# Rework of the start-up phase: packed conditioning scalars, fewer boundary DMAs, first four stencil tiles split over GpSimd, ScalarE and VectorE in borrowed buffers, weight folding one step earlier

A Trainium2 kernel in raw Bass, reviewed for correctness before it was run.

## The reference

~~~python
import numpy as np
import jax
import jax.numpy as jnp
def _softmax(x, axis=-1):
    return jax.nn.softmax(x, axis=axis)
def _gelu(x):
    return jax.nn.gelu(x, approximate=True)
def _silu(x):
    return jax.nn.silu(x)
def _sigmoid(x):
    return jax.nn.sigmoid(x)
def _layernorm(x, axis=-1, eps=1e-05):
    m = jnp.mean(x, axis=axis, keepdims=True)
    v = jnp.var(x, axis=axis, keepdims=True)
    return (x - m) / jnp.sqrt(v + eps)
def _scatter_add(tgt, idx, src, axis=0):
    return tgt.at[idx].add(src)
def _segment_sum(src, seg, n):
    return jax.ops.segment_sum(src, seg, n)
kernel_name = 'mk_adaln_ffn_d1_seqx_r2_a35757'
def setup_inputs(seed: int=0):
    np.random.seed(seed)
    _w = jnp.asarray
    def _rec_inputs():
        import jax
        import jax.numpy as jnp
        _rk = jax.random.key(seed)
        x = 0.5 + 0.2887 * jax.random.normal(jax.random.fold_in(_rk, 1), (8, 1024, 512), jnp.float32)
        _lenS = 1024 - jax.random.randint(jax.random.fold_in(_rk, 7), (8,), 0, max(1, 1024 // 4) + 1, jnp.int32)
        _lenS2 = 1024 - jax.random.randint(jax.random.fold_in(_rk, 8), (8,), 0, max(1, 1024 // 4) + 1, jnp.int32)
        condB_zX = jax.random.uniform(jax.random.fold_in(_rk, 11), (8,), jnp.float32, 0.0, 0.983423)
        condB_zY = jax.random.uniform(jax.random.fold_in(_rk, 12), (8,), jnp.float32, 0.0, 0.979075)
        condB_zR = jax.random.uniform(jax.random.fold_in(_rk, 13), (8,), jnp.float32, 0.0, 0.9968)
        return (x, condB_zX, condB_zY, condB_zR)
    x, condB_zX, condB_zY, condB_zR = _rec_inputs()
    def _L0_cond_setup():
        import jax, jax.numpy as jnp
        import numpy as np
        key = jax.random.key(seed)
        k1, k2, k3, k4 = jax.random.split(key, 4)
        B, H, W = (64, 512, 512)
        return {'y': jax.random.uniform(k1, (B, H, W), dtype=jnp.float32), 'zX': jax.random.uniform(k2, (B, 1), dtype=jnp.float32), 'zY': jax.random.uniform(k3, (B, 1), dtype=jnp.float32), 'zR': jax.random.uniform(k4, (B, 1), dtype=jnp.float32), 'dx': 1, 'dy': 1}
    _L0_cond_all = _L0_cond_setup()
    _L0_cond_in = {k: v for k, v in _L0_cond_all.items() if k in ()}
    del _L0_cond_all
    def _L0_ffn_setup():
        import jax, jax.numpy as jnp
        import numpy as np
        LORA_DIM = 16
        LORA_TOKEN_INDEX = 1
        B, S, D, H = (4, 1024, 512, 2048)
        key = jax.random.key(seed)
        ks = jax.random.split(key, 6)
        x = jax.random.normal(ks[0], (B, S, D), dtype=jnp.float32)
        W1 = jax.random.normal(ks[1], (H, D), dtype=jnp.float32) * 0.02
        b1 = jnp.zeros((H,), dtype=jnp.float32)
        W2 = jax.random.normal(ks[2], (D, H), dtype=jnp.float32) * 0.02
        b2 = jnp.zeros((D,), dtype=jnp.float32)
        scale = jnp.asarray(0.001, dtype=jnp.float32)
        return {'x': x, 'W1': W1, 'b1': b1, 'W2': W2, 'b2': b2, 'scale': scale}
    _L0_ffn_all = _L0_ffn_setup()
    _L0_ffn_in = {k: v for k, v in _L0_ffn_all.items() if k in ('W1', 'b1', 'W2', 'b2', 'scale')}
    del _L0_ffn_all
    return {'x': x, 'condB_zX': condB_zX, 'condB_zY': condB_zY, 'condB_zR': condB_zR, 'L0_ffn_W1': _L0_ffn_in['W1'], 'L0_ffn_b1': _L0_ffn_in['b1'], 'L0_ffn_W2': _L0_ffn_in['W2'], 'L0_ffn_b2': _L0_ffn_in['b2'], 'L0_ffn_scale': _L0_ffn_in['scale']}
def reference(x, condB_zX, condB_zY, condB_zR, L0_ffn_W1, L0_ffn_b1, L0_ffn_W2, L0_ffn_b2, L0_ffn_scale):
    import jax
    import jax.numpy as jnp
    def _L0_cond_ref(y, zX, zY, zR, dx, dy):
        import jax, jax.numpy as jnp
        import numpy as np
        yp_x = jnp.pad(y, ((0, 0), (0, 0), (1, 1)), mode='reflect')
        lap_x = (yp_x[:, :, :-2] - 2.0 * y + yp_x[:, :, 2:]) / (dx * dx)
        yp_y = jnp.pad(y, ((0, 0), (1, 1), (0, 0)), mode='reflect')
        lap_y = (yp_y[:, :-2, :] - 2.0 * y + yp_y[:, 2:, :]) / (dy * dy)
        du_dt = zX[:, :, None] * lap_x + zY[:, :, None] * lap_y + zR[:, :, None] * y * (1.0 - y)
        return du_dt
    def _L0_ffn_ref(x, W1, b1, W2, b2, scale):
        import jax, jax.numpy as jnp
        import numpy as np
        LORA_DIM = 16
        LORA_TOKEN_INDEX = 1
        B, S, D, H = (4, 1024, 512, 2048)
        Bx, Sx, Dx = x.shape
        Hx = W1.shape[0]
        lt = jax.lax.dynamic_slice_in_dim(x, LORA_TOKEN_INDEX, LORA_DIM, axis=1)
        even = lt[:, ::2, :]
        odd = lt[:, 1::2, :]
        m1 = (even[:, :4, :, None] * odd[:, :4, None, :]).reshape(Bx, Hx, Dx)
        m2 = (even[:, 4:, :, None] * odd[:, 4:, None, :]).reshape(Bx, Dx, Hx)
        h = jnp.einsum('bsd,hd->bsh', x, W1) + scale * jnp.einsum('bsd,bhd->bsh', x, m1) + b1
        h = jax.nn.gelu(h, approximate=False)
        out = jnp.einsum('bsh,oh->bso', h, W2) + scale * jnp.einsum('bsh,boh->bso', h, m2) + b2
        return out
    x = x + _L0_ffn_ref(_L0_cond_ref(x, condB_zX[:, None], condB_zY[:, None], condB_zR[:, None], 1, 1), L0_ffn_W1, L0_ffn_b1, L0_ffn_W2, L0_ffn_b2, L0_ffn_scale)
    return x
_drawn_inputs = setup_inputs
def setup_inputs(seed=0):
    import zlib
    import numpy as np
    out = dict(_drawn_inputs(seed))
    spreads = {'L0_ffn_b1': (0.0, 0.1), 'L0_ffn_b2': (0.0, 0.1)}
    factors = {'condB_zR': 3.461}
    for name, (base, spread) in spreads.items():
        noise = np.random.default_rng([zlib.crc32(name.encode()), seed]).standard_normal(out[name].shape)
        drawn = base * np.exp(spread * noise) if base else spread * noise
        out[name] = jnp.asarray(drawn.astype(out[name].dtype))
    for name, factor in factors.items():
        out[name] = (out[name] * factor).astype(out[name].dtype)
    return out
~~~

## The kernel before

This version passed the check below.

~~~python
import concourse.bass as bass
from concourse import mybir
from contextlib import ExitStack
def adaln_ffn_kernel(nc: bass.Bass, xT, x, zX, zY, zR, w1, b1, w2, b2, scale, out):
    f32 = mybir.dt.float32
    f32r = mybir.dt.float32r
    ALU = mybir.AluOpType
    ACT = mybir.ActivationFunctionType
    B, S, D = 8, 1024, 512
    NH = 2 * B
    NK = 16
    G = NH * NK
    NP = 8
    NST = 3
    DRAM_EP = nc.dram_tensor("ep_scratch", (B * 8, D), f32, kind="Internal").ap()
    def w_step(n):
        b, k = divmod(n, NK)
        return k - 2 if b == 0 else 16 * (2 * b - 1) + 2 + int(1.75 * k)
    def p_step(m):
        H, n = divmod(m, NP)
        return -1 if H == 0 else 16 * (H - 1) + 1 + int(1.7 * n)
    def sc_step(b):
        return -1 if b == 0 else 16 * (2 * b - 2) + 6
    ctx = ExitStack()
    with ctx:
        def sb(name, shape, dt=f32):
            return ctx.enter_context(nc.sbuf_tensor(name, shape, dt))
        def sem(name):
            return ctx.enter_context(nc.semaphore(name))
        Wh = sb("Wh", [128, NK, 1024], f32r)
        Wl = sb("Wl", [128, NK, 1024], f32r)
        yh = sb("yh", [128, 2, 4, 512], f32r)
        yl = sb("yl", [128, 2, 4, 512], f32r)
        gh = sb("gh", [128, 2, 512], f32r)
        gl = sb("gl", [128, 2, 512], f32r)
        stg = sb("stg", [128, NST, 1024])
        EB = sb("EB", [128, 2, 1024])
        xr = sb("xr", [128, 4, 512])
        b2t = sb("b2t", [128, 512])
        X = sb("X", [128, 2, 6, 130])
        T = sb("T", [128, 2, 4, 64])
        XS = sb("XS", [128, 6, 18])
        SC = sb("SC", [128, 2, 4, 8])
        b1t = sb("b1t", [128, NK])
        zt = sb("zt", [128, 5, B])
        zn = sb("zn", [64, 6])
        po = [ctx.enter_context(nc.psum_tensor(f"po{t}", [128, 512], f32)) for t in range(4)]
        ph = [ctx.enter_context(nc.psum_tensor(f"ph{t}", [128, 512], f32)) for t in range(4)]
        s_l1 = sem("s_l1")
        s_l2 = sem("s_l2")
        s_o = sem("s_o")
        s_ge = sem("s_ge")
        s_gh = sem("s_gh")
        s_gl = sem("s_gl")
        s_st = sem("s_st")
        s_wh = sem("s_wh")
        s_wl = sem("s_wl")
        s_af = sem("s_af")
        s_y = sem("s_y")
        s_yh = sem("s_yh")
        s_yl = sem("s_yl")
        s_ev = sem("s_ev")
        s_xb = sem("s_xb")
        s_sc = sem("s_sc")
        s_v = sem("s_v")
        s_ep = sem("s_ep")
        d_c = sem("d_c")
        d_zn = sem("d_zn")
        d_b2 = sem("d_b2")
        d_N = sem("d_N")
        d_ep = sem("d_ep")
        d_xs = sem("d_xs")
        d_st = [sem(f"d_st{i}") for i in range(NST)]
        d_eb = [sem(f"d_eb{i}") for i in range(2)]
        d_X = [sem(f"d_X{i}") for i in range(2)]
        d_xr = [sem(f"d_xr{i}") for i in range(4)]
        d_out = [sem(f"d_out{i}") for i in range(4)]
        N = xr[0:64, 0:3, :]
        nW = xr[0:64, 3, :]
        nA = EB[0:64, 1, 0:512]
        nB = EB[0:64, 1, 512:1024]
        block = ctx.enter_context(nc.Block())
        queue = []
        def at(step, fn):
            queue.append((step, len(queue), fn))
        def rows(dst, b, t0, n, s):
            def src(p0, np_, d0, nd):
                return bass.AP(xT.tensor, (b * D + d0) * S + t0, [[4 * S, np_], [S, nd], [1, n]])
            return [(dst[1:127, :, :], src(1, 126, 3, 6)),
                    (dst[0:1, 1:6, :], src(0, 1, 0, 5)), (dst[0:1, 0:1, :], src(0, 1, 1, 1)),
                    (dst[127:128, 0:5, :], src(127, 1, 507, 5)), (dst[127:128, 5:6, :], src(127, 1, 510, 1))]
        def load_X(i):
            def fn(e):
                H, tile = divmod(i, 4)
                b, t0 = H // 2, (H % 2) * 512 + 128 * tile
                if i >= 2:
                    e.wait_ge(s_y, 2 * (i - 2) + 2)
                lo = 1 if t0 == 0 else 0
                hi = 129 if t0 + 128 == S else 130
                for dst, src in rows(X[:, i % 2, :, lo:hi], b, t0 - 1 + lo, hi - lo, None):
                    e.dma_start(dst, src).then_inc(d_X[i % 2], 16)
            at(-5 if i < 2 else p_step(2 * (i - 2) + 1) + 0.7, fn)
        def load_XS(b):
            def fn(e):
                if b:
                    e.wait_ge(s_sc, b)
                for dst, src in rows(XS[:, :, :], b, 0, 18, None):
                    e.dma_start(dst, src).then_inc(d_xs, 16)
            at(-8 if b == 0 else sc_step(b - 1) + 1.5, fn)
        def load_stg(n):
            def fn(e):
                k = n % NK
                if n >= NST:
                    e.wait_ge(s_wl, n - NST + 1)
                e.dma_start(stg[:, n % NST, 0:512], w1[k]).then_inc(d_st[n % NST], 16)
                e.dma_start(stg[:, n % NST, 512:1024], w2[k]).then_inc(d_st[n % NST], 16)
            at(-6 if n < NST else w_step(n - NST) + 2, fn)
        def load_EB(v):
            def fn(e):
                b, j = divmod(v, 4)
                if v == 0:
                    e.wait_ge(d_ep, 16)
                if v >= 2:
                    e.wait_ge(s_st, 4 * (v - 2) + 4)
                r = 8 * b
                e.dma_start(EB[:, v % 2, 0:512], DRAM_EP[r + j:r + j + 1, :].broadcast_to([128, 512]))\
                 .then_inc(d_eb[v % 2], 16)
                e.dma_start(EB[:, v % 2, 512:1024].rearrange("p (i q) -> p i q", i=4),
                            bass.AP(DRAM_EP.tensor, (r + 4) * D + j * 128, [[0, 128], [D, 4], [1, 128]]))\
                 .then_inc(d_eb[v % 2], 16)
            at(-3 if v < 2 else w_step(4 * (v - 2) + 3) + 1, fn)
        def load_xr(H):
            def fn(e):
                b, t0 = H // 2, (H % 2) * 512
                for t in range(4):
                    if H == 0:
                        e.wait_ge(d_ep, 16)
                    else:
                        e.wait_ge(d_out[t], 16 * H)
                    e.dma_start(xr[:, t, :], x[b, t0 + 128 * t:t0 + 128 * (t + 1), :]).then_inc(d_xr[t], 16)
            at(2 if H == 0 else 16 * H + 4, fn)
        def store(H):
            def fn(e):
                b, t0 = H // 2, (H % 2) * 512
                for t in range(4):
                    e.wait_ge(s_ev, 4 * H + t + 1)
                    e.dma_start(out[b, t0 + 128 * t:t0 + 128 * (t + 1), :], xr[:, t, :]).then_inc(d_out[t], 16)
            at(16 * (H + 1) + 1, fn)
        def load_first(e):
            for b in range(B):
                e.dma_start(N[8 * b:8 * b + 8, :, :].rearrange("p a d -> p (a d)"),
                            bass.AP(x.tensor, b * S * D, [[2 * D, 8], [1, 3 * D]])).then_inc(d_N, 16)
            for i, z in enumerate((zX, zY, zR)):
                e.dma_start(zn[:, i:i + 1], bass.AP(z.tensor, 0, [[1, 8], [0, 8], [1, 1]])).then_inc(d_zn, 16)
            e.dma_start(zn[:, 5:6], bass.AP(scale.tensor, 0, [[0, 64], [1, 1]])).then_inc(d_zn, 16)
            for i, z in enumerate((zX, zY, zR)):
                e.dma_start(zt[:, i, :], bass.AP(z.tensor, 0, [[0, 128], [1, 8]])).then_inc(d_c, 16)
            e.dma_start(b1t[:, :].rearrange("p (j c) -> p j c", j=4),
                        b1.rearrange("(j p c) -> p j c", j=4, c=4)).then_inc(d_c, 16)
            e.dma_start(b2t[:, :], bass.AP(b2.tensor, 0, [[0, 128], [1, 512]])).then_inc(d_b2, 16)
        at(-10, load_first)
        def store_ep(e):
            e.wait_ge(s_ep, 1)
            e.dma_start(DRAM_EP[:, :], N[:, 0, :]).then_inc(d_ep, 16)
        at(-4, store_ep)
        for i in range(4 * NH):
            load_X(i)
        for b in range(B):
            load_XS(b)
        for n in range(B * NK):
            load_stg(n)
        for v in range(4 * B):
            load_EB(v)
        for H in range(NH):
            load_xr(H)
            store(H)
        queue.sort(key=lambda q: q[:2])
        @block.sync
        def _(e):
            for _, _, fn in queue:
                fn(e)
            for t in range(4):
                e.wait_ge(d_out[t], 16 * NH)
        w_at, w_after, p_at, p_after, sc_at = {}, {}, {}, {}, {}
        for n in range(B * NK):
            if w_step(n) >= 0:
                w_at.setdefault(w_step(n), []).append(n)
            w_after.setdefault(max(w_step(n) + 1, 0), []).append(n)
        for m in range(NP, NP * NH):
            p_at.setdefault(p_step(m), []).append(m)
            p_after.setdefault(p_step(m) + 1, []).append(m)
        for b in range(1, B):
            sc_at.setdefault(sc_step(b), []).append(b)
        last = G + 1
        @block.gpsimd
        def _(e):
            e.wait_ge(d_b2, 16)
            for H in range(NH):
                for t in range(4):
                    e.wait_ge(d_xr[t], 16 * (H + 1))
                    e.tensor_tensor(xr[:, t, :], xr[:, t, :], b2t[:, :], ALU.add).then_inc(s_xb, 1)
        @block.tensor
        def _(e):
            def l1(g):
                H, k = divmod(g, NK)
                b, h = divmod(H, 2)
                if k == 0:
                    e.wait_ge(s_yl, NP * (H + 1))
                if h == 0:
                    e.wait_ge(s_wl, NK * b + k + 1)
                if g >= 4:
                    e.wait_ge(s_gl, g - 3)
                for c in range(4):
                    wc = slice(128 * c, 128 * c + 128)
                    e.matmul(ph[g % 4][:, :], Wh[:, k, wc], yh[:, h, c, :], start=(c == 0), stop=False)
                    e.matmul(ph[g % 4][:, :], Wh[:, k, wc], yl[:, h, c, :], start=False, stop=False)
                    mm = e.matmul(ph[g % 4][:, :], Wl[:, k, wc], yh[:, h, c, :], start=False, stop=(c == 3))
                mm.then_inc(s_l1, 1)
            def l2(g):
                H, k = divmod(g, NK)
                e.wait_ge(s_gl, g + 1)
                for t in range(4):
                    if k == 0 and H > 0:
                        e.wait_ge(s_ev, 4 * (H - 1) + t + 1)
                    st = slice(128 * t, 128 * t + 128)
                    e.matmul(po[t][:, :], gh[:, g % 2, st], Wh[:, k, 512:1024], start=(k == 0), stop=False)
                    e.matmul(po[t][:, :], gh[:, g % 2, st], Wl[:, k, 512:1024], start=False, stop=False)
                    mm = e.matmul(po[t][:, :], gl[:, g % 2, st], Wh[:, k, 512:1024], start=False, stop=(k == NK - 1))
                    if k == NK - 1:
                        mm.then_inc(s_o, 1)
                        if t == 3:
                            mm = None
                if mm is not None:
                    mm.then_inc(s_l2, 1)
            for g in range(G + 1):
                if g < G:
                    l1(g)
                if g > 0:
                    l2(g - 1)
        def l2_done(e, g):
            H, k = divmod(g, NK)
            if k == NK - 1:
                e.wait_ge(s_o, 4 * (H + 1))
            else:
                e.wait_ge(s_l2, (NK - 1) * H + k + 1)
        @block.scalar
        def _(e):
            def affine(m):
                H, n = divmod(m, NP)
                tile = 4 * H + n // 2
                e.wait_ge(d_X[tile % 2], 80 * (tile // 2 + 1))
                if m:
                    e.wait_ge(s_yl, m)
                o = 1 + 64 * (n % 2)
                e.activation(T[:, 0, :, :], X[:, tile % 2, 1:5, o:o + 64], ACT.Identity,
                             bias=zt[:, 4, H // 2:H // 2 + 1], scale=zt[:, 3, H // 2:H // 2 + 1]).then_inc(s_af, 1)
            def yhi(m):
                H, n = divmod(m, NP)
                e.wait_ge(s_y, m + 1)
                if n == 0 and H >= 2:
                    e.wait_ge(s_l1, NK * (H - 1))
                e.activation(yh[:, H % 2, :, 64 * n:64 * n + 64], T[:, 0, :, :], ACT.Copy).then_inc(s_yh, 1)
            def whi(n):
                b, k = divmod(n, NK)
                e.wait_ge(s_st, n + 1)
                if b:
                    l2_done(e, NK * (2 * b - 1) + k)
                e.activation(Wh[:, k, :], stg[:, n % NST, :], ACT.Copy).then_inc(s_wh, 1)
            e.wait_ge(d_c, 64)
            e.wait_ge(s_v, 4)
            for m in range(NP):
                affine(m)
                if m == 0:
                    whi(0)
                yhi(m)
            for g in range(last):
                if g < G:
                    e.wait_ge(s_l1, g + 1)
                    e.activation(ph[g % 4][:, :], ph[g % 4][:, :], ACT.Gelu,
                                 bias=b1t[:, g % NK:g % NK + 1]).then_inc(s_ge, 1)
                    e.wait_ge(s_ge, g + 1)
                    if g >= 2:
                        l2_done(e, g - 2)
                    e.activation(gh[:, g % 2, :], ph[g % 4][:, :], ACT.Copy).then_inc(s_gh, 1)
                for n in w_after.get(g, []):
                    if n:
                        whi(n)
                for m in p_after.get(g, []):
                    yhi(m)
                for m in p_at.get(g, []):
                    affine(m)
        @block.vector
        def _(e):
            links = [0]
            def link(ins):
                links[0] += 1
                ins.then_inc(s_v, 1)
            def linked():
                e.wait_ge(s_v, links[0])
            def fold(n):
                b, k = divmod(n, NK)
                j, c = divmod(k, 4)
                v = 4 * b + j
                e.wait_ge(d_st[n % NST], 32 * (n // NST + 1))
                if c == 0:
                    e.wait_ge(d_eb[v % 2], 32 * (v // 2 + 1))
                if k == 0:
                    e.wait_ge(s_sc, b + 1)
                for cd in range(4):
                    sl = slice(128 * cd, 128 * cd + 128)
                    e.scalar_tensor_tensor(stg[:, n % NST, sl], EB[:, v % 2, 128 * c:128 * c + 128],
                                           SC[:, b % 2, cd, j:j + 1], stg[:, n % NST, sl], ALU.mult, ALU.add)
                for i in range(4):
                    sl = slice(512 + 128 * i, 640 + 128 * i)
                    op = e.scalar_tensor_tensor(stg[:, n % NST, sl], EB[:, v % 2, sl],
                                                SC[:, b % 2, c, 4 + i:5 + i], stg[:, n % NST, sl], ALU.mult, ALU.add)
                op.then_inc(s_st, 1)
            def wlo(n):
                e.wait_ge(s_wh, n + 1)
                k = n % NK
                e.tensor_tensor(Wl[:, k, :], stg[:, n % NST, :], Wh[:, k, :].bitcast(f32), ALU.subtract)\
                 .then_inc(s_wl, 1)
            def piece(m):
                H, n = divmod(m, NP)
                b, h = divmod(H, 2)
                tile = 4 * H + n // 2
                x_ = X[:, tile % 2, :, :]
                e.wait_ge(d_X[tile % 2], 80 * (tile // 2 + 1))
                if h == 0 and n == 0:
                    link(e.tensor_copy(x_[:, :, 0:1], x_[:, :, 2:3]))
                if h == 1 and n == 6:
                    link(e.tensor_copy(x_[:, :, 129:130], x_[:, :, 127:128]))
                o = 1 + 64 * (n % 2)
                if m:
                    e.wait_ge(s_y, m)
                link(e.tensor_tensor(T[:, 1, :, :], x_[:, 0:4, o:o + 64], x_[:, 2:6, o:o + 64], ALU.add))
                e.wait_ge(s_af, m + 1)
                link(e.tensor_tensor(T[:, 0, :, :], T[:, 0, :, :], x_[:, 1:5, o:o + 64], ALU.mult))
                linked()
                link(e.scalar_tensor_tensor(T[:, 0, :, :], T[:, 1, :, :], zt[:, 0, b:b + 1], T[:, 0, :, :],
                                            ALU.mult, ALU.add))
                linked()
                link(e.tensor_tensor(T[:, 1, :, :], x_[:, 1:5, o - 1:o + 63], x_[:, 1:5, o + 1:o + 65], ALU.add))
                linked()
                e.scalar_tensor_tensor(T[:, 0, :, :], T[:, 1, :, :], zt[:, 1, b:b + 1], T[:, 0, :, :],
                                       ALU.mult, ALU.add).then_inc(s_y, 1)
            def ylo(m):
                H, n = divmod(m, NP)
                e.wait_ge(s_yh, m + 1)
                sl = slice(64 * n, 64 * n + 64)
                e.tensor_tensor(yl[:, H % 2, :, sl], T[:, 0, :, :], yh[:, H % 2, :, sl].bitcast(f32), ALU.subtract)\
                 .then_inc(s_yl, 1)
            def scalars(b):
                e.wait_ge(d_xs, 80 * (b + 1))
                if b >= 2:
                    e.wait_ge(s_st, NK * (b - 1))
                cen = XS[:, 1:5, 2:17:2]
                o = SC[:, b % 2, :, :]
                tb = T[:, 1, :, 0:8]
                link(e.tensor_scalar(o, cen, zt[:, 3, b:b + 1], zt[:, 4, b:b + 1], ALU.mult, ALU.add))
                link(e.tensor_tensor(tb, XS[:, 0:4, 2:17:2], XS[:, 2:6, 2:17:2], ALU.add))
                linked()
                link(e.tensor_tensor(o, o, cen, ALU.mult))
                linked()
                link(e.scalar_tensor_tensor(o, tb, zt[:, 0, b:b + 1], o, ALU.mult, ALU.add))
                linked()
                link(e.tensor_tensor(tb, XS[:, 1:5, 1:16:2], XS[:, 1:5, 3:18:2], ALU.add))
                linked()
                e.scalar_tensor_tensor(o, tb, zt[:, 1, b:b + 1], o, ALU.mult, ALU.add).then_inc(s_sc, 1)
                e.wait_ge(s_sc, b + 1)
            def glo(g):
                e.wait_ge(s_gh, g + 1)
                e.tensor_tensor(gl[:, g % 2, :], ph[g % 4][:, :], gh[:, g % 2, :].bitcast(f32), ALU.subtract)\
                 .then_inc(s_gl, 1)
            def evac(H):
                for t in range(4):
                    e.wait_ge(s_o, 4 * H + t + 1)
                    e.wait_ge(s_xb, 4 * H + t + 1)
                    e.tensor_tensor(xr[:, t, :], po[t][:, :], xr[:, t, :], ALU.add).then_inc(s_ev, 1)
            def coefficients(z, w):
                link(e.tensor_scalar(z[3], z[2], -1.0, None, ALU.mult))
                link(e.tensor_tensor(z[4], z[0], z[1], ALU.add))
                linked()
                link(e.tensor_scalar(z[4], z[4], -2.0, None, ALU.mult))
                linked()
                link(e.tensor_tensor(z[4], z[4], z[2], ALU.add))
                linked()
            e.wait_ge(d_c, 64)
            coefficients([zt[:, i, :] for i in range(5)], B)
            e.wait_ge(d_zn, 64)
            coefficients([zn[:, i:i + 1] for i in range(5)], 1)
            e.wait_ge(d_N, 16 * B)
            link(e.tensor_tensor(nA, N[:, 0, :], N[:, 2, :], ALU.add))
            link(e.tensor_tensor(nB[:, 1:511], N[:, 1, 0:510], N[:, 1, 2:512], ALU.add))
            link(e.tensor_scalar(nB[:, 0:1], N[:, 1, 1:2], 2.0, None, ALU.mult))
            link(e.tensor_scalar(nB[:, 511:512], N[:, 1, 510:511], 2.0, None, ALU.mult))
            link(e.tensor_scalar(nW, N[:, 1, :], zn[:, 3:4], zn[:, 4:5], ALU.mult, ALU.add))
            linked()
            link(e.tensor_tensor(nW, nW, N[:, 1, :], ALU.mult))
            linked()
            link(e.scalar_tensor_tensor(nW, nB, zn[:, 0:1], nW, ALU.mult, ALU.add))
            linked()
            link(e.scalar_tensor_tensor(nW, nA, zn[:, 1:2], nW, ALU.mult, ALU.add))
            linked()
            e.tensor_scalar(N[:, 0, :].rearrange("p (c q) -> p c q", c=4),
                            nW.rearrange("p (q c) -> p c q", c=4), zn[:, 5:6], None, ALU.mult).then_inc(s_ep, 1)
            scalars(0)
            piece(0)
            fold(0)
            ylo(0)
            wlo(0)
            for m in range(1, NP):
                piece(m)
                ylo(m)
            fold(1)
            for g in range(last):
                if g < G:
                    glo(g)
                if g % NK == 0 and g > 0:
                    evac(g // NK - 1)
                for n in w_after.get(g, []):
                    if n:
                        wlo(n)
                for m in p_after.get(g, []):
                    ylo(m)
                for b in sc_at.get(g, []):
                    scalars(b)
                for n in w_at.get(g, []):
                    fold(n)
                for m in p_at.get(g, []):
                    piece(m)
_INS = ["xT", "x", "zX", "zY", "zR", "w1", "b1", "w2", "b2", "scale"]
def kernel(x, condB_zX, condB_zY, condB_zR, L0_ffn_W1, L0_ffn_b1, L0_ffn_W2, L0_ffn_b2, L0_ffn_scale):
    import numpy as _np
    import concourse.bacc as _bacc
    from concourse import mybir as _mybir
    from concourse.bass_utils import run_bass_kernel_spmd as _run
    x = _np.asarray(x)
    w1 = _np.asarray(L0_ffn_W1).reshape(4, 128, 4, 128, 4).transpose(0, 2, 3, 4, 1).reshape(16, 128, 512)
    w2 = _np.asarray(L0_ffn_W2).reshape(512, 4, 128, 4).transpose(1, 3, 2, 0).reshape(16, 128, 512)
    data = {
        "xT": x.transpose(0, 2, 1), "x": x, "zX": condB_zX, "zY": condB_zY, "zR": condB_zR,
        "w1": w1, "b1": L0_ffn_b1, "w2": w2, "b2": L0_ffn_b2, "scale": _np.asarray(L0_ffn_scale).reshape(1),
    }
    nc = _bacc.Bacc("TRN2", target_bir_lowering=False, num_devices=1)
    arrays, args = {}, []
    for name in _INS:
        a = _np.ascontiguousarray(data[name])
        arrays[f"in_{name}_dram"] = a
        args.append(nc.dram_tensor(f"in_{name}_dram", a.shape, _mybir.dt.from_np(a.dtype), kind="ExternalInput").ap())
    args.append(nc.dram_tensor("out_0_dram", (8, 1024, 512), _mybir.dt.float32, kind="ExternalOutput").ap())
    adaln_ffn_kernel(nc, *args)
    r = _run(nc, [arrays], core_ids=[0])
    return r.results[0]["out_0_dram"]
~~~

## The change

The change shortens the time before the first matmul. The three conditioning vectors arrive as one packed tensor, the halo loads shrink from five DMAs to three, and the first 512 tokens are processed as four 128-token tiles. GpSimd computes the neighbour sums, ScalarE the affine term and VectorE the combination. Scratch for these tiles is borrowed from `T`, `b2t`, `stg` and `xr` before their normal use, and weight folding starts one step earlier so that the first layer is fed sooner.

~~~diff
--- before.py
+++ after.py
@@ -1,8 +1,8 @@
 import concourse.bass as bass
 from concourse import mybir
 from contextlib import ExitStack
-def adaln_ffn_kernel(nc: bass.Bass, xT, x, zX, zY, zR, w1, b1, w2, b2, scale, out):
+def adaln_ffn_kernel(nc: bass.Bass, xT, x, z, w1, b1, w2, b2, scale, out):
     f32 = mybir.dt.float32
     f32r = mybir.dt.float32r
     ALU = mybir.AluOpType
     ACT = mybir.ActivationFunctionType
@@ -14,9 +14,9 @@
     NST = 3
     DRAM_EP = nc.dram_tensor("ep_scratch", (B * 8, D), f32, kind="Internal").ap()
     def w_step(n):
         b, k = divmod(n, NK)
-        return k - 2 if b == 0 else 16 * (2 * b - 1) + 2 + int(1.75 * k)
+        return k - 3 if b == 0 else 16 * (2 * b - 1) + 2 + int(1.75 * k)
     def p_step(m):
         H, n = divmod(m, NP)
         return -1 if H == 0 else 16 * (H - 1) + 1 + int(1.7 * n)
     def sc_step(b):
@@ -41,9 +41,12 @@
         T = sb("T", [128, 2, 4, 64])
         XS = sb("XS", [128, 6, 18])
         SC = sb("SC", [128, 2, 4, 8])
         b1t = sb("b1t", [128, NK])
-        zt = sb("zt", [128, 5, B])
+        scr = sb("scr", [128, 4, 8])
+        junk = sb("junk", [128, 1])
+        zt = sb("zt", [128, B, 3])
+        zc = sb("zc", [128, 2, B])
         zn = sb("zn", [64, 6])
         po = [ctx.enter_context(nc.psum_tensor(f"po{t}", [128, 512], f32)) for t in range(4)]
         ph = [ctx.enter_context(nc.psum_tensor(f"ph{t}", [128, 512], f32)) for t in range(4)]
         s_l1 = sem("s_l1")
@@ -63,8 +66,12 @@
         s_xb = sem("s_xb")
         s_sc = sem("s_sc")
         s_v = sem("s_v")
         s_ep = sem("s_ep")
+        s_na = sem("s_na")
+        s_nw = sem("s_nw")
+        s_ab = sem("s_ab")
+        d_b1 = sem("d_b1")
         d_c = sem("d_c")
         d_zn = sem("d_zn")
         d_b2 = sem("d_b2")
         d_N = sem("d_N")
@@ -78,44 +85,55 @@
         N = xr[0:64, 0:3, :]
         nW = xr[0:64, 3, :]
         nA = EB[0:64, 1, 0:512]
         nB = EB[0:64, 1, 512:1024]
+        def first_tile(i):
+            t4 = lambda a: a.rearrange("p (c s) -> p c s", c=4)
+            if i in (0, 2):
+                t = (T[:, :, :, :].rearrange("p a c s -> p (a c s)"), stg[:, 2, 0:512], stg[:, 2, 512:1024])
+            elif i == 1:
+                t = (b2t[:, :], stg[:, 1, 0:512], stg[:, 1, 512:1024])
+            else:
+                t = (xr[:, 0, :], xr[:, 1, :], xr[:, 2, :])
+            return X[:, i % 2, :, :], [t4(a) for a in t]
         block = ctx.enter_context(nc.Block())
         queue = []
         def at(step, fn):
             queue.append((step, len(queue), fn))
-        def rows(dst, b, t0, n, s):
-            def src(p0, np_, d0, nd):
-                return bass.AP(xT.tensor, (b * D + d0) * S + t0, [[4 * S, np_], [S, nd], [1, n]])
-            return [(dst[1:127, :, :], src(1, 126, 3, 6)),
-                    (dst[0:1, 1:6, :], src(0, 1, 0, 5)), (dst[0:1, 0:1, :], src(0, 1, 1, 1)),
-                    (dst[127:128, 0:5, :], src(127, 1, 507, 5)), (dst[127:128, 5:6, :], src(127, 1, 510, 1))]
+        def rows(dst, b, t0, n):
+            def src(d0, *dims):
+                return bass.AP(xT.tensor, (b * D + d0) * S + t0, [*dims, [1, n]])
+            return [(dst[:, 1:5, :], src(0, [4 * S, 128], [S, 4])),
+                    (dst[1:127, 0:6:5, :], src(3, [4 * S, 126], [5 * S, 2])),
+                    (dst[0:128:127, 0:6:5, :], src(1, [506 * S, 2], [3 * S, 2]))]
         def load_X(i):
             def fn(e):
                 H, tile = divmod(i, 4)
                 b, t0 = H // 2, (H % 2) * 512 + 128 * tile
                 if i >= 2:
                     e.wait_ge(s_y, 2 * (i - 2) + 2)
                 lo = 1 if t0 == 0 else 0
                 hi = 129 if t0 + 128 == S else 130
-                for dst, src in rows(X[:, i % 2, :, lo:hi], b, t0 - 1 + lo, hi - lo, None):
+                for dst, src in rows(X[:, i % 2, :, lo:hi], b, t0 - 1 + lo, hi - lo):
                     e.dma_start(dst, src).then_inc(d_X[i % 2], 16)
-            at(-5 if i < 2 else p_step(2 * (i - 2) + 1) + 0.7, fn)
+            at([-9, -8.5, -6, -5][i] if i < 4 else max(p_step(2 * (i - 2) + 1) + 0.7, 1), fn)
         def load_XS(b):
             def fn(e):
-                if b:
+                if b > 1:
                     e.wait_ge(s_sc, b)
-                for dst, src in rows(XS[:, :, :], b, 0, 18, None):
+                for dst, src in rows(XS[:, :, :], b, 0, 18):
                     e.dma_start(dst, src).then_inc(d_xs, 16)
-            at(-8 if b == 0 else sc_step(b - 1) + 1.5, fn)
+            at(1.5 if b == 1 else sc_step(b - 1) + 1.5, fn)
         def load_stg(n):
             def fn(e):
                 k = n % NK
                 if n >= NST:
                     e.wait_ge(s_wl, n - NST + 1)
+                elif n:
+                    e.wait_ge(s_y, 2 * n + 2)
                 e.dma_start(stg[:, n % NST, 0:512], w1[k]).then_inc(d_st[n % NST], 16)
                 e.dma_start(stg[:, n % NST, 512:1024], w2[k]).then_inc(d_st[n % NST], 16)
-            at(-6 if n < NST else w_step(n - NST) + 2, fn)
+            at([None, -5.5, -4.5][n] if n < NST else w_step(n - NST) + 2, fn)
         def load_EB(v):
             def fn(e):
                 b, j = divmod(v, 4)
                 if v == 0:
@@ -127,15 +145,15 @@
                  .then_inc(d_eb[v % 2], 16)
                 e.dma_start(EB[:, v % 2, 512:1024].rearrange("p (i q) -> p i q", i=4),
                             bass.AP(DRAM_EP.tensor, (r + 4) * D + j * 128, [[0, 128], [D, 4], [1, 128]]))\
                  .then_inc(d_eb[v % 2], 16)
-            at(-3 if v < 2 else w_step(4 * (v - 2) + 3) + 1, fn)
+            at(-7 if v < 2 else w_step(4 * (v - 2) + 3) + 1, fn)
         def load_xr(H):
             def fn(e):
                 b, t0 = H // 2, (H % 2) * 512
                 for t in range(4):
                     if H == 0:
-                        e.wait_ge(d_ep, 16)
+                        e.wait_ge(s_yl, 8)
                     else:
                         e.wait_ge(d_out[t], 16 * H)
                     e.dma_start(xr[:, t, :], x[b, t0 + 128 * t:t0 + 128 * (t + 1), :]).then_inc(d_xr[t], 16)
             at(2 if H == 0 else 16 * H + 4, fn)
@@ -146,29 +164,26 @@
                     e.wait_ge(s_ev, 4 * H + t + 1)
                     e.dma_start(out[b, t0 + 128 * t:t0 + 128 * (t + 1), :], xr[:, t, :]).then_inc(d_out[t], 16)
             at(16 * (H + 1) + 1, fn)
         def load_first(e):
-            for b in range(B):
-                e.dma_start(N[8 * b:8 * b + 8, :, :].rearrange("p a d -> p (a d)"),
-                            bass.AP(x.tensor, b * S * D, [[2 * D, 8], [1, 3 * D]])).then_inc(d_N, 16)
-            for i, z in enumerate((zX, zY, zR)):
-                e.dma_start(zn[:, i:i + 1], bass.AP(z.tensor, 0, [[1, 8], [0, 8], [1, 1]])).then_inc(d_zn, 16)
+            e.dma_start(zt[:, :, :].rearrange("p b i -> p (b i)"), bass.AP(z.tensor, 0, [[0, 128], [1, 24]])).then_inc(d_c, 16)
+            e.dma_start(N, bass.AP(x.tensor, 0, [[S * D, 8], [2 * D, 8], [D, 3], [1, D]])).then_inc(d_N, 16)
+            e.dma_start(zn[:, 0:3], bass.AP(z.tensor, 0, [[3, 8], [0, 8], [1, 3]])).then_inc(d_zn, 16)
             e.dma_start(zn[:, 5:6], bass.AP(scale.tensor, 0, [[0, 64], [1, 1]])).then_inc(d_zn, 16)
-            for i, z in enumerate((zX, zY, zR)):
-                e.dma_start(zt[:, i, :], bass.AP(z.tensor, 0, [[0, 128], [1, 8]])).then_inc(d_c, 16)
-            e.dma_start(b1t[:, :].rearrange("p (j c) -> p j c", j=4),
-                        b1.rearrange("(j p c) -> p j c", j=4, c=4)).then_inc(d_c, 16)
+        at(-10, load_first)
+        def load_b2(e):
+            e.wait_ge(s_yl, 4)
             e.dma_start(b2t[:, :], bass.AP(b2.tensor, 0, [[0, 128], [1, 512]])).then_inc(d_b2, 16)
-        at(-10, load_first)
+        at(-3.5, load_b2)
         def store_ep(e):
             e.wait_ge(s_ep, 1)
             e.dma_start(DRAM_EP[:, :], N[:, 0, :]).then_inc(d_ep, 16)
-        at(-4, store_ep)
+        at(-8, store_ep)
         for i in range(4 * NH):
             load_X(i)
-        for b in range(B):
+        for b in range(1, B):
             load_XS(b)
-        for n in range(B * NK):
+        for n in range(1, B * NK):
             load_stg(n)
         for v in range(4 * B):
             load_EB(v)
         for H in range(NH):
@@ -193,8 +208,22 @@
             sc_at.setdefault(sc_step(b), []).append(b)
         last = G + 1
         @block.gpsimd
         def _(e):
+            e.wait_ge(d_N, 16)
+            e.tensor_tensor(nA, N[:, 0, :], N[:, 2, :], ALU.add).then_inc(s_na, 1)
+            for i in range(4):
+                x_, (_, tb, ta) = first_tile(i)
+                e.wait_ge(d_X[i % 2], 48 * (i // 2 + 1))
+                if i == 2:
+                    e.wait_ge(s_y, 2)
+                if i == 3:
+                    e.wait_ge(d_ep, 16)
+                if i == 0:
+                    e.tensor_copy(x_[:, :, 0:1], x_[:, :, 2:3]).then_inc(s_ab, 1)
+                    e.wait_ge(s_ab, 1)
+                e.tensor_tensor(tb, x_[:, 0:4, 1:129], x_[:, 2:6, 1:129], ALU.add).then_inc(s_ab, 1)
+                e.tensor_tensor(ta, x_[:, 1:5, 0:128], x_[:, 1:5, 2:130], ALU.add).then_inc(s_ab, 1)
             e.wait_ge(d_b2, 16)
             for H in range(NH):
                 for t in range(4):
                     e.wait_ge(d_xr[t], 16 * (H + 1))
@@ -247,14 +276,14 @@
         def _(e):
             def affine(m):
                 H, n = divmod(m, NP)
                 tile = 4 * H + n // 2
-                e.wait_ge(d_X[tile % 2], 80 * (tile // 2 + 1))
+                e.wait_ge(d_X[tile % 2], 48 * (tile // 2 + 1))
                 if m:
                     e.wait_ge(s_yl, m)
                 o = 1 + 64 * (n % 2)
                 e.activation(T[:, 0, :, :], X[:, tile % 2, 1:5, o:o + 64], ACT.Identity,
-                             bias=zt[:, 4, H // 2:H // 2 + 1], scale=zt[:, 3, H // 2:H // 2 + 1]).then_inc(s_af, 1)
+                             bias=zc[:, 1, H // 2:H // 2 + 1], scale=zc[:, 0, H // 2:H // 2 + 1]).then_inc(s_af, 1)
             def yhi(m):
                 H, n = divmod(m, NP)
                 e.wait_ge(s_y, m + 1)
                 if n == 0 and H >= 2:
@@ -265,15 +294,37 @@
                 e.wait_ge(s_st, n + 1)
                 if b:
                     l2_done(e, NK * (2 * b - 1) + k)
                 e.activation(Wh[:, k, :], stg[:, n % NST, :], ACT.Copy).then_inc(s_wh, 1)
-            e.wait_ge(d_c, 64)
-            e.wait_ge(s_v, 4)
-            for m in range(NP):
-                affine(m)
-                if m == 0:
+            e.dma_start(stg[:, 0, 0:512], w1[0]).then_inc(d_st[0], 16)
+            e.dma_start(stg[:, 0, 512:1024], w2[0]).then_inc(d_st[0], 16)
+            e.dma_start(b1t[:, :].rearrange("p (j c) -> p j c", j=4),
+                        b1.rearrange("(j p c) -> p j c", j=4, c=4)).then_inc(d_b1, 16)
+            e.wait_ge(d_c, 16)
+            e.activation(junk[:, :], zt[:, 0, 0:1], ACT.Gelu)
+            e.wait_ge(d_N, 16)
+            e.wait_ge(s_v, 8)
+            e.activation(nW, N[:, 1, :], ACT.Identity, bias=zn[:, 4:5], scale=zn[:, 3:4]).then_inc(s_nw, 1)
+            def first_affine(i):
+                x_, (t0, _, _) = first_tile(i)
+                e.wait_ge(d_X[i % 2], 48 * (i // 2 + 1))
+                if i == 2:
+                    e.wait_ge(s_yl, 2)
+                if i == 3:
+                    e.wait_ge(d_ep, 16)
+                e.activation(t0, x_[:, 1:5, 1:129], ACT.Identity,
+                             bias=zc[:, 1, 0:1], scale=zc[:, 0, 0:1]).then_inc(s_af, 2)
+            first_affine(0)
+            first_affine(1)
+            for i in range(4):
+                e.wait_ge(s_y, 2 * i + 2)
+                e.activation(yh[:, 0, :, 128 * i:128 * i + 128], first_tile(i)[1][0], ACT.Copy).then_inc(s_yh, 2)
+                if i < 2:
+                    first_affine(i + 2)
+                if i == 2:
                     whi(0)
-                yhi(m)
+            whi(1)
+            e.wait_ge(d_b1, 16)
             for g in range(last):
                 if g < G:
                     e.wait_ge(s_l1, g + 1)
                     e.activation(ph[g % 4][:, :], ph[g % 4][:, :], ACT.Gelu,
@@ -282,9 +333,9 @@
                     if g >= 2:
                         l2_done(e, g - 2)
                     e.activation(gh[:, g % 2, :], ph[g % 4][:, :], ACT.Copy).then_inc(s_gh, 1)
                 for n in w_after.get(g, []):
-                    if n:
+                    if n > 1:
                         whi(n)
                 for m in p_after.get(g, []):
                     yhi(m)
                 for m in p_at.get(g, []):
@@ -324,9 +375,9 @@
                 H, n = divmod(m, NP)
                 b, h = divmod(H, 2)
                 tile = 4 * H + n // 2
                 x_ = X[:, tile % 2, :, :]
-                e.wait_ge(d_X[tile % 2], 80 * (tile // 2 + 1))
+                e.wait_ge(d_X[tile % 2], 48 * (tile // 2 + 1))
                 if h == 0 and n == 0:
                     link(e.tensor_copy(x_[:, :, 0:1], x_[:, :, 2:3]))
                 if h == 1 and n == 6:
                     link(e.tensor_copy(x_[:, :, 129:130], x_[:, :, 127:128]))
@@ -336,38 +387,40 @@
                 link(e.tensor_tensor(T[:, 1, :, :], x_[:, 0:4, o:o + 64], x_[:, 2:6, o:o + 64], ALU.add))
                 e.wait_ge(s_af, m + 1)
                 link(e.tensor_tensor(T[:, 0, :, :], T[:, 0, :, :], x_[:, 1:5, o:o + 64], ALU.mult))
                 linked()
-                link(e.scalar_tensor_tensor(T[:, 0, :, :], T[:, 1, :, :], zt[:, 0, b:b + 1], T[:, 0, :, :],
+                link(e.scalar_tensor_tensor(T[:, 0, :, :], T[:, 1, :, :], zt[:, b, 0:1], T[:, 0, :, :],
                                             ALU.mult, ALU.add))
                 linked()
                 link(e.tensor_tensor(T[:, 1, :, :], x_[:, 1:5, o - 1:o + 63], x_[:, 1:5, o + 1:o + 65], ALU.add))
                 linked()
-                e.scalar_tensor_tensor(T[:, 0, :, :], T[:, 1, :, :], zt[:, 1, b:b + 1], T[:, 0, :, :],
+                e.scalar_tensor_tensor(T[:, 0, :, :], T[:, 1, :, :], zt[:, b, 1:2], T[:, 0, :, :],
                                        ALU.mult, ALU.add).then_inc(s_y, 1)
             def ylo(m):
                 H, n = divmod(m, NP)
                 e.wait_ge(s_yh, m + 1)
                 sl = slice(64 * n, 64 * n + 64)
                 e.tensor_tensor(yl[:, H % 2, :, sl], T[:, 0, :, :], yh[:, H % 2, :, sl].bitcast(f32), ALU.subtract)\
                  .then_inc(s_yl, 1)
             def scalars(b):
-                e.wait_ge(d_xs, 80 * (b + 1))
+                if b:
+                    e.wait_ge(d_xs, 48 * b)
                 if b >= 2:
                     e.wait_ge(s_st, NK * (b - 1))
-                cen = XS[:, 1:5, 2:17:2]
+                x_ = XS[:, :, :] if b else X[:, 0, :, 1:19]
+                cen = x_[:, 1:5, 2:17:2]
                 o = SC[:, b % 2, :, :]
-                tb = T[:, 1, :, 0:8]
-                link(e.tensor_scalar(o, cen, zt[:, 3, b:b + 1], zt[:, 4, b:b + 1], ALU.mult, ALU.add))
-                link(e.tensor_tensor(tb, XS[:, 0:4, 2:17:2], XS[:, 2:6, 2:17:2], ALU.add))
+                tb = scr[:, :, :]
+                link(e.tensor_scalar(o, cen, zc[:, 0, b:b + 1], zc[:, 1, b:b + 1], ALU.mult, ALU.add))
+                link(e.tensor_tensor(tb, x_[:, 0:4, 2:17:2], x_[:, 2:6, 2:17:2], ALU.add))
                 linked()
                 link(e.tensor_tensor(o, o, cen, ALU.mult))
                 linked()
-                link(e.scalar_tensor_tensor(o, tb, zt[:, 0, b:b + 1], o, ALU.mult, ALU.add))
-                linked()
-                link(e.tensor_tensor(tb, XS[:, 1:5, 1:16:2], XS[:, 1:5, 3:18:2], ALU.add))
-                linked()
-                e.scalar_tensor_tensor(o, tb, zt[:, 1, b:b + 1], o, ALU.mult, ALU.add).then_inc(s_sc, 1)
+                link(e.scalar_tensor_tensor(o, tb, zt[:, b, 0:1], o, ALU.mult, ALU.add))
+                linked()
+                link(e.tensor_tensor(tb, x_[:, 1:5, 1:16:2], x_[:, 1:5, 3:18:2], ALU.add))
+                linked()
+                e.scalar_tensor_tensor(o, tb, zt[:, b, 1:2], o, ALU.mult, ALU.add).then_inc(s_sc, 1)
                 e.wait_ge(s_sc, b + 1)
             def glo(g):
                 e.wait_ge(s_gh, g + 1)
                 e.tensor_tensor(gl[:, g % 2, :], ph[g % 4][:, :], gh[:, g % 2, :].bitcast(f32), ALU.subtract)\
@@ -376,51 +429,71 @@
                 for t in range(4):
                     e.wait_ge(s_o, 4 * H + t + 1)
                     e.wait_ge(s_xb, 4 * H + t + 1)
                     e.tensor_tensor(xr[:, t, :], po[t][:, :], xr[:, t, :], ALU.add).then_inc(s_ev, 1)
-            def coefficients(z, w):
+            def coefficients(z):
                 link(e.tensor_scalar(z[3], z[2], -1.0, None, ALU.mult))
                 link(e.tensor_tensor(z[4], z[0], z[1], ALU.add))
                 linked()
                 link(e.tensor_scalar(z[4], z[4], -2.0, None, ALU.mult))
                 linked()
                 link(e.tensor_tensor(z[4], z[4], z[2], ALU.add))
                 linked()
-            e.wait_ge(d_c, 64)
-            coefficients([zt[:, i, :] for i in range(5)], B)
-            e.wait_ge(d_zn, 64)
-            coefficients([zn[:, i:i + 1] for i in range(5)], 1)
-            e.wait_ge(d_N, 16 * B)
-            link(e.tensor_tensor(nA, N[:, 0, :], N[:, 2, :], ALU.add))
+            e.wait_ge(d_c, 16)
+            coefficients([zt[:, :, 0], zt[:, :, 1], zt[:, :, 2], zc[:, 0, :], zc[:, 1, :]])
+            e.wait_ge(d_zn, 32)
+            coefficients([zn[:, i:i + 1] for i in range(5)])
+            e.wait_ge(d_N, 16)
             link(e.tensor_tensor(nB[:, 1:511], N[:, 1, 0:510], N[:, 1, 2:512], ALU.add))
             link(e.tensor_scalar(nB[:, 0:1], N[:, 1, 1:2], 2.0, None, ALU.mult))
             link(e.tensor_scalar(nB[:, 511:512], N[:, 1, 510:511], 2.0, None, ALU.mult))
-            link(e.tensor_scalar(nW, N[:, 1, :], zn[:, 3:4], zn[:, 4:5], ALU.mult, ALU.add))
-            linked()
+            e.wait_ge(s_nw, 1)
             link(e.tensor_tensor(nW, nW, N[:, 1, :], ALU.mult))
             linked()
             link(e.scalar_tensor_tensor(nW, nB, zn[:, 0:1], nW, ALU.mult, ALU.add))
             linked()
+            e.wait_ge(s_na, 1)
             link(e.scalar_tensor_tensor(nW, nA, zn[:, 1:2], nW, ALU.mult, ALU.add))
             linked()
             e.tensor_scalar(N[:, 0, :].rearrange("p (c q) -> p c q", c=4),
                             nW.rearrange("p (q c) -> p c q", c=4), zn[:, 5:6], None, ALU.mult).then_inc(s_ep, 1)
+            def first_stencil(i):
+                x_, (t0, tb, ta) = first_tile(i)
+                e.wait_ge(s_af, 2 * i + 2)
+                link(e.tensor_tensor(t0, t0, x_[:, 1:5, 1:129], ALU.mult))
+                linked()
+                e.wait_ge(s_ab, 2 * i + 2)
+                link(e.scalar_tensor_tensor(t0, tb, zt[:, 0, 0:1], t0, ALU.mult, ALU.add))
+                linked()
+                e.wait_ge(s_ab, 2 * i + 3)
+                e.scalar_tensor_tensor(t0, ta, zt[:, 0, 1:2], t0, ALU.mult, ALU.add).then_inc(s_y, 2)
+            def first_lo(i):
+                sl = slice(128 * i, 128 * i + 128)
+                e.wait_ge(s_yh, 2 * i + 2)
+                e.tensor_tensor(yl[:, 0, :, sl], first_tile(i)[1][0], yh[:, 0, :, sl].bitcast(f32),
+                                ALU.subtract).then_inc(s_yl, 2)
+            e.wait_ge(d_X[0], 48)
             scalars(0)
-            piece(0)
+            first_stencil(0)
+            first_stencil(1)
+            first_lo(0)
+            first_stencil(2)
+            first_lo(1)
             fold(0)
-            ylo(0)
+            first_stencil(3)
+            first_lo(2)
             wlo(0)
-            for m in range(1, NP):
-                piece(m)
-                ylo(m)
+            first_lo(3)
             fold(1)
+            fold(2)
+            wlo(1)
             for g in range(last):
                 if g < G:
                     glo(g)
                 if g % NK == 0 and g > 0:
                     evac(g // NK - 1)
                 for n in w_after.get(g, []):
-                    if n:
+                    if n > 1:
                         wlo(n)
                 for m in p_after.get(g, []):
                     ylo(m)
                 for b in sc_at.get(g, []):
@@ -428,9 +501,9 @@
                 for n in w_at.get(g, []):
                     fold(n)
                 for m in p_at.get(g, []):
                     piece(m)
-_INS = ["xT", "x", "zX", "zY", "zR", "w1", "b1", "w2", "b2", "scale"]
+_INS = ["xT", "x", "z", "w1", "b1", "w2", "b2", "scale"]
 def kernel(x, condB_zX, condB_zY, condB_zR, L0_ffn_W1, L0_ffn_b1, L0_ffn_W2, L0_ffn_b2, L0_ffn_scale):
     import numpy as _np
     import concourse.bacc as _bacc
     from concourse import mybir as _mybir
@@ -438,9 +511,9 @@
     x = _np.asarray(x)
     w1 = _np.asarray(L0_ffn_W1).reshape(4, 128, 4, 128, 4).transpose(0, 2, 3, 4, 1).reshape(16, 128, 512)
     w2 = _np.asarray(L0_ffn_W2).reshape(512, 4, 128, 4).transpose(1, 3, 2, 0).reshape(16, 128, 512)
     data = {
-        "xT": x.transpose(0, 2, 1), "x": x, "zX": condB_zX, "zY": condB_zY, "zR": condB_zR,
+        "xT": x.transpose(0, 2, 1), "x": x, "z": _np.stack([condB_zX, condB_zY, condB_zR], axis=1),
         "w1": w1, "b1": L0_ffn_b1, "w2": w2, "b2": L0_ffn_b2, "scale": _np.asarray(L0_ffn_scale).reshape(1),
     }
     nc = _bacc.Bacc("TRN2", target_bir_lowering=False, num_devices=1)
     arrays, args = {}, []
~~~

## The check

The check is the build for the chip, then a run in the instruction-level simulator with its race detector on. The run must end, and the outputs must be finite and agree with the reference within bounds. The ways it can end:

A. it passes
B. a data race: two accesses to the same memory (SBUF, PSUM or DRAM) that nothing orders, a PSUM bank conflict among them
C. a semaphore race: a wait that different increments can meet, or an increment or clear that is not ordered with a wait and can change what the wait sees
D. deadlock or hang: instructions wait on each other for ever, whether the build finds the cycle, the simulator stops, or the run times out
E. NaN or inf turns up in an output or on the way
F. wrong values: finite, but they differ from the reference by more than the check allows
G. a read of memory that was never written or still holds another tile's data, or an access out of bounds
H. the build refuses the kernel: no space, an operand or instruction that the hardware rules do not allow, or a check of the builder such as low-precision accumulation
I. the chip stops the program with an error

## The review, before the run

**Borrowed buffers (most risk).** Tiles 0 and 2 use `T` and `stg[:,2]`. Tile 1 uses `b2t` and `stg[:,1]`. Tile 3 uses `xr[:,0..2]`.
- `T`: `first_affine(2)` waits `s_yl >= 2`, so `first_lo(0)` has finished reading. `piece(8)` later writes `T[:,1]`, which `first_lo(2)` read on the same engine. `l1(0)` waits `s_yl >= 8`, and `s_l1`, `s_gh` and `glo(0)` carry that back to VectorE before step 1.
- `stg[:,2]`: GpSimd tile 2 waits `s_y >= 2`. `load_stg(2)` waits `2*n+2 = 6`, after `first_stencil(2)`.
- `stg[:,1]`: `load_stg(1)` waits `s_y >= 4`, after `first_stencil(1)`.
- `b2t`: `load_b2` waits `s_yl >= 4`, after `first_lo(1)`. GpSimd then waits `d_b2`.
- `xr`: it holds `N` and `nW` first. ScalarE and GpSimd wait `d_ep >= 16` before tile 3. That follows `s_ep`, hence every read of `N`, `nA` and `nW`. `load_xr(0)` waits `s_yl >= 8`.
- `EB[:,1]` (`nA`, `nB`): `load_EB(0)` waits `d_ep` before either EB load.

**X slots.** `load_X(2)` to `load_X(5)` wait `s_y` of 2, 4, 6, 8. Each follows a stencil that has waited on both `s_af` and `s_ab`. `scalars(0)` reads `X[:,0,:,1:19]` and completes before `first_stencil(0)`. GpSimd's reflect copy writes column 0 only, which is disjoint from the concurrent reads. The old kernel already had that pattern.

**Counts.**
- `s_ab`: 1 for the copy, then 2 per tile, giving 3, 5, 7, 9. The waits are `2i+2` and `2i+3`, which match.
- `s_af`, `s_y`, `s_yh` and `s_yl` rise by 2 per tile and end at 8, as `piece(8)`, `affine(8)` and `l1(0)` expect.
- `d_X` and `d_xs` get 3 × 16 = 48 per load. `XS` starts at b=1 and waits `48 * b`.
- `d_zn` is 32, `d_c` and `d_N` are 16, and the two coefficient calls make 8 links for `s_v >= 8`.
- `d_st[0]` gets its first 32 from the ScalarE queue. `load_stg(3)` adds more only after `s_wl >= 1`.

**Deadlock.**
- SP order is `store_ep`, EB 0/1, X2, stg1, X3, stg2, b2, stg3, stg4. Every wait is met by work that does not need a later SP item.
- VectorE `first_stencil(3)` needs X3, which needs only `s_y >= 4`.
- `whi(0)` needs `fold(0)`, which needs `first_lo(1)` and hence ScalarE's second copy, issued earlier.
- At step 0, `wlo(2)` and `fold(3)` run; `load_stg(5)` waits `s_wl >= 3` and `load_EB(2)` waits `s_st >= 4`. Both are met. The filter `n > 1` matches the prologue's `whi` and `wlo` of 0 and 1.

**Indices.**
- Halo rows for p=1..126: channel 3+4(p-1) = 4p-1, and five more gives 4p+4.
- Edges: partition 0 gets channels 1 and 4, partition 127 gets 507 and 510. This is the correct reflection.
- `X` column 1+j is token j, so `scalars(0)` sees the same tokens as `XS`.
- `z` is stacked as [8,3] and `zt[:, b, i]` agrees. `zn` uses step 3 over batches. `N` reads tokens 2j..2j+2.
- X and Y coefficients still go to the channel and token sums respectively.

**Space.** The addition is about 160 bytes, near 212,200 of about 212,800 bytes per partition. This is tight but fits.

**Numerics and uninitialised reads.** The arithmetic is the same, every scratch area is written before it is read, and `junk` is never read.

**Least trust.** The builder's acceptance of new forms deserves the least trust:
- The partition-stepped destination `dst[0:128:127, 0:6:5, :]`.
- The four-dimension source for `N`, which merges to [8,8,1536].
- Compute increments of 2. The Trainium skill's overview gives compute semaphores increments of 1, though its wording does not say that a builder refuses more.

The old `zn` load already paired [64,1] with [8,8,1], which supports the reshaping. A partition step in dim 0 agrees with the skill's DMA page. A detector that widened the partition step to a full range would report a race with `dst[1:127, ...]`.

A 0.78, B 0.06, C 0.02, D 0.03, E 0.01, F 0.02, G 0.02, H 0.05, I 0.01

Forecast: A

## The result

The version passed the check.

## An earlier try

An earlier version of this change failed with a data race:

~~~text
RaceCondition: Single-core race (core 0)
WRITE(b2t) without proper synchronization with prior op READ(b2t) which is DVE instruction #32, but this WRITE is only synchronized with DVE instructions through #31. The current op is SDMA packets on HWDGE queue of SP (qSPDynamicHW) engines 0,1,2,3,4,5,6,7,8,9,10,11,12,13,14,15 (#25 on engine 0).
Prior Instruction I-10443 : DVE TensorTensor out=[dt.float32r@yl_set+128:[[4096, 128], [512, 4], [1, 128]]] in=[dt.float32@b2t_set:[[512, 128], [1, 512]], dt.float32@yh_set+128:[[4096, 128], [512, 4], [1, 128]]] op=AluOpType.subtract  update:S[s_yl]+=2
Current Instruction I-84 :  SP DMACopy wait:S[s_y]>=4 out=[dt.float32@b2t_set:[[512, 128], [1, 512]]] in=[dt.float32@in_b2_dram_set:[[0, 128], [1, 512]]] queue=qSPDynamicHW mode=Copy oob_is_err=True cce_op=AluOpType.bypass single_packet=False ant_dge_precooked=True  update:S[d_b2]+=16
~~~

From that version to this one:

~~~diff
--- before.py
+++ after.py
@@ -129,7 +129,7 @@
                 if n >= NST:
                     e.wait_ge(s_wl, n - NST + 1)
                 elif n:
-                    e.wait_ge(s_y, 2 * n + 2 if n == 2 else 4)
+                    e.wait_ge(s_y, 2 * n + 2)
                 e.dma_start(stg[:, n % NST, 0:512], w1[k]).then_inc(d_st[n % NST], 16)
                 e.dma_start(stg[:, n % NST, 512:1024], w2[k]).then_inc(d_st[n % NST], 16)
             at([None, -5.5, -4.5][n] if n < NST else w_step(n - NST) + 2, fn)
@@ -152,7 +152,7 @@
                 b, t0 = H // 2, (H % 2) * 512
                 for t in range(4):
                     if H == 0:
-                        e.wait_ge(s_y, 8)
+                        e.wait_ge(s_yl, 8)
                     else:
                         e.wait_ge(d_out[t], 16 * H)
                     e.dma_start(xr[:, t, :], x[b, t0 + 128 * t:t0 + 128 * (t + 1), :]).then_inc(d_xr[t], 16)
@@ -171,7 +171,7 @@
             e.dma_start(zn[:, 5:6], bass.AP(scale.tensor, 0, [[0, 64], [1, 1]])).then_inc(d_zn, 16)
         at(-10, load_first)
         def load_b2(e):
-            e.wait_ge(s_y, 4)
+            e.wait_ge(s_yl, 4)
             e.dma_start(b2t[:, :], bass.AP(b2.tensor, 0, [[0, 128], [1, 512]])).then_inc(d_b2, 16)
         at(-3.5, load_b2)
         def store_ep(e):
@@ -388,12 +388,12 @@
                 e.wait_ge(s_af, m + 1)
                 link(e.tensor_tensor(T[:, 0, :, :], T[:, 0, :, :], x_[:, 1:5, o:o + 64], ALU.mult))
                 linked()
-                link(e.scalar_tensor_tensor(T[:, 0, :, :], T[:, 1, :, :], zt[:, b, 0:0 + 1], T[:, 0, :, :],
+                link(e.scalar_tensor_tensor(T[:, 0, :, :], T[:, 1, :, :], zt[:, b, 0:1], T[:, 0, :, :],
                                             ALU.mult, ALU.add))
                 linked()
                 link(e.tensor_tensor(T[:, 1, :, :], x_[:, 1:5, o - 1:o + 63], x_[:, 1:5, o + 1:o + 65], ALU.add))
                 linked()
-                e.scalar_tensor_tensor(T[:, 0, :, :], T[:, 1, :, :], zt[:, b, 1:1 + 1], T[:, 0, :, :],
+                e.scalar_tensor_tensor(T[:, 0, :, :], T[:, 1, :, :], zt[:, b, 1:2], T[:, 0, :, :],
                                        ALU.mult, ALU.add).then_inc(s_y, 1)
             def ylo(m):
                 H, n = divmod(m, NP)
@@ -415,11 +415,11 @@
                 linked()
                 link(e.tensor_tensor(o, o, cen, ALU.mult))
                 linked()
-                link(e.scalar_tensor_tensor(o, tb, zt[:, b, 0:0 + 1], o, ALU.mult, ALU.add))
+                link(e.scalar_tensor_tensor(o, tb, zt[:, b, 0:1], o, ALU.mult, ALU.add))
                 linked()
                 link(e.tensor_tensor(tb, x_[:, 1:5, 1:16:2], x_[:, 1:5, 3:18:2], ALU.add))
                 linked()
-                e.scalar_tensor_tensor(o, tb, zt[:, b, 1:1 + 1], o, ALU.mult, ALU.add).then_inc(s_sc, 1)
+                e.scalar_tensor_tensor(o, tb, zt[:, b, 1:2], o, ALU.mult, ALU.add).then_inc(s_sc, 1)
                 e.wait_ge(s_sc, b + 1)
             def glo(g):
                 e.wait_ge(s_gh, g + 1)
~~~

## Which parts matter

Each of these was run through the same check:

- the change without its part at lines 269 to 345 (from `e.wait_ge(d_c, 64)`) of the kernel before: was refused by the build ("IndexError: slice (Some(3), Some(4), None) for dimension 2 is out of range [0, 3] for [128, 8, 3] /   line 503, in kernel: adaln_ffn_kernel(nc, *args) /   line 321, in adaln_ffn_kernel: @block.vector")
- the change without its part at lines 354 to 398 (from `e.wait_ge(d_xs, 80 * (b + 1))`) of the kernel before: was refused by the build ("IndexError: slice (Some(3), Some(4), None) for dimension 2 is out of range [0, 3] for [128, 8, 3] /   line 525, in kernel: adaln_ffn_kernel(nc, *args) /   line 343, in adaln_ffn_kernel: @block.vector")

## Why

The version passed, so the ordering below held as built. The riskiest idea is the borrowed scratch: `first_tile` places the first four tiles in buffers that DMAs or, for `T`, the regular pieces fill soon after.

**`b2t`.** It is `t0` of tile 1. VectorE updates it in `first_stencil(1)`, ScalarE copies from it, and `first_lo(1)` reads it last. The earlier try refilled it after `s_y >= 4`, the count reached by `first_stencil(1)`. The race report names a DVE subtract that reads `b2t`, writes `yl_set+128` and adds 2 to `s_yl`. That is `first_lo(1)`. Now `load_b2` runs `e.wait_ge(s_yl, 4)`, the count that this subtract itself completes. ScalarE's read is covered too, because `first_lo(1)` waits `s_yh >= 4`.

**`xr`.** It is first `N` and `nW`, then tile 3. `first_affine(3)` and GpSimd's tile 3 wait `d_ep >= 16`, after the last use of `N`. For the refill, `load_xr(0)` went from `s_y` to `e.wait_ge(s_yl, 8)`. The old count by itself stops short of `first_lo(3)`, which reads `xr[:, 0, :]`. Read from the code, though, it did not race: `load_stg(4)`, earlier in the SP queue, waits `s_wl >= 2`, and `wlo(1)` stands after `first_lo(3)` in VectorE order. The new wait names the reader directly; it was not run on its own, and the report names only `b2t`.

**`stg`.** Slots 1 and 2 hold only `tb` and `ta`, whose last reader is `first_stencil`. There `e.wait_ge(s_y, 2 * n + 2)` is enough. The edit to this line changes no value: 4 and 6 both before and after.

**`T`.** It serves tiles 0 and 2 and then the regular pieces. `first_affine(2)` waits `s_yl >= 2`, so `first_lo(0)` has read it. In VectorE order `first_lo(0)` stands before `first_stencil(2)`, which waits on `s_af` from that affine. Swapping these two would deadlock (not run): `first_stencil(2)` would wait for the affine, and the affine for a `first_lo(0)` queued behind it. `scalars` now uses `scr`; its old `T[:, 1, :, 0:8]` would overlap `first_affine(0)`'s write to all of `T` with nothing ordering the two (not run).

**`X`.** `load_X(i)` waits on `s_y` for tile i-2. Each `first_stencil` has by then waited on ScalarE through `s_af` and on GpSimd through `s_ab`. `scalars(0)` ends before `first_stencil(0)` on VectorE.

**Counts.**
- The two `coefficients` calls make eight links, so `e.wait_ge(s_v, 8)` covers both `zc` and `zn`. The old 4 would leave `zn` unordered (not run).
- Each halo load is now three DMAs, hence 48.
- With `w_step` at `k - 3`, `w_after` gives 0, 1 and 2 at step 0. The prologue does 0 and 1, so the filter must be `n > 1`. The old `if n:` would run `whi(1)` and `wlo(1)` twice and push `s_wh` and `s_wl` one ahead (not run).

**Layout.** `zt` went from `[128, 5, B]` to `[128, B, 3]`. Both runs with a part left out were refused with slice 3 to 4 out of range in dimension 2 of `[128, 8, 3]`. That fits an old `b:b + 1` index at b = 3; batches 0 to 2 would have indexed legally but wrongly.

**Not settled.** Those two runs stopped in the build, so they say nothing about the synchronisation in those parts. Apart from `load_b2`'s wait, which the earlier try ran with a count that was too early, no wait was shown by a run to be needed. The failing try stopped at its first race.

## On a chip

The simulator pass does not show how a chip's DMA queues treat the destination `dst[0:128:127, 0:6:5, :]`, which steps 127 partitions in dim 0. The Trainium skill's DMA page says that the partition is taken from dim 0 only, which agrees with the form, but gives no measurement of such a step. The gain in start-up time is also open, since no timing is shown.

## The review in hindsight

The forecast was right. The step that decided it was following each borrowed buffer to its last reader rather than its last writer: "`load_b2` waits `s_yl >= 4`, after `first_lo(1)`" and "`load_xr(0)` waits `s_yl >= 8`". Those are the two waits whose meaning differs from the earlier try. The first is where that try raced; the second was already covered by the SP queue's earlier `s_wl` waits. The review also rightly let `stg` go on `s_y`, because `first_lo` never reads it.

The places it trusted least, the partition-stepped destination, the four-dimension source and the increments of 2, were all accepted by build and simulator.

One gap: it did not name the move of `tb` in `scalars` from `T` to `scr` as a needed ordering fix. It only said that scratch is written before it is read. The old line beside `first_affine(0)`, which writes all of `T`, would have shown why the move matters.

## What to carry to other kernels

When a buffer is lent as scratch and then refilled by DMA, list every access to the scratch, on every engine, and check that the refill's waits come after each of them. A count that marks the value as computed is too early if a later instruction still reads it and no other wait orders that read, as `b2t` showed. Decide this per buffer: in one tile some buffers die at the compute step and others one step later. When the axes of a small table are swapped, recheck every index, because a stale one can stay in range for the first few trips.
